# A change to a kernel

A Trainium2 kernel in raw Bass. Each change is traced through the code before it is run; then its result is given, and at the end why.

## The inputs

From the reference program:

~~~python
kernel_name = 'mk_perceiver_d1_seqx_r8_638a38'
~~~

The reference program's inputs, by name, type and shape:

~~~text
x: float32 [128, 32, 256]
ctx_1024: float32 [128, 257, 128]
L0_xattn_Wq: float32 [256, 2048]
L0_xattn_Wk: float32 [128, 2048]
L0_xattn_Wv: float32 [128, 2048]
L0_xattn_Wo: float32 [2048, 256]
L0_xattn_gq: float32 [128]
L0_xattn_gk: float32 [128]
L0_attn_mu_x: float32 [256]
L0_attn_Wx1: float32 [256, 160]
L0_attn_Wx2: float32 [5, 32, 256]
L0_attn_Wr: float32 [256, 128]
L0_attn_Ww1: float32 [256, 64]
L0_attn_Ww2: float32 [64, 128]
L0_attn_bw: float32 [128]
L0_attn_Wk: float32 [256, 128]
L0_attn_Wv: float32 [256, 256]
L0_attn_Wg: float32 [256, 256]
L0_attn_bonus: float32 [32, 4]
L0_attn_gn_w: float32 [8]
L0_attn_gn_b: float32 [8]
L0_attn_Wo: float32 [256, 256]
L0_ffn_w_gate: float32 [1024, 256]
L0_ffn_w_up: float32 [1024, 256]
L0_ffn_w_down: float32 [256, 1024]
~~~

## The kernel

This version passes the check below. Parts that the changes do not touch are left out, as marked.

~~~python
from contextlib import ExitStack
import concourse.bass as bass
from concourse import mybir
F32=mybir.dt.float32; F32R=mybir.dt.float32r; BF16=mybir.dt.bfloat16; I32=mybir.dt.int32
ACT=mybir.ActivationFunctionType; ALU=mybir.AluOpType; AX=mybir.AxisListType
P=128
MAGIC = 12582912.0
EPS = 1e-5
def new_semaphore(nc, held, name):
    held.append(nc.alloc_semaphore(name))
    return held[-1]
def ge(eng, sem, val):
    if isinstance(val, int) and val <= 0: return
    eng.wait_ge(sem, val)
def wait_apart(eng, mark, const, *waits):
    for sem, val in waits:
# ... lines 17 to 26 left out
def key_norms(nc, held, ctx_dram, wk_dram, rk_dram, wq_dram, wv_dram, wo_dram, wq, wk, wv, wo):
    B, SKV, C = ctx_dram.shape
    N = wk_dram.shape[1]
    H = N // P
    GROUPS = B // 4
    HALF = 4 * P
    CH = N // 2
    with ExitStack() as st:
        sb = lambda n, s, d: st.enter_context(nc.sbuf_tensor(n, s, d))
        pb = lambda n, s, d: st.enter_context(nc.psum_tensor(n, s, d))
        sem = lambda n: new_semaphore(nc, held, n)
        ident = sb("kn_ident", [P, P], F32)
# ... lines 39 to 59 left out
        keys = [pb(f"kn_keys{i}", [P, CH], F32) for i in range(3)]
# ... lines 61 to 216 left out
        def _(act):
# ... lines 218 to 223 left out
            def split_rows(m, j, loads):
                s, half = (j // 2) % 2, j % 2
# ... lines 226 to 285 left out
        def _(dve):
# ... lines 287 to 294 left out
            def double_rows(m, j):
                s, half = (j // 2) % 2, j % 2
# ... lines 297 to 308 left out
            def sums(m, j, n):
                kind, k, c = UNITS[n]
                if n == 0 and j % 2 == 0:
                    before = m // 2 - 1 if isinstance(m, int) else sums_g[0]
# ... lines 313 to 322 left out
                col = sums_column(j, k, c)
# ... lines 324 to 368 left out
        def _(pool):
# ... lines 370 to 385 left out
            def inverse_root(g, s, sums, width=8 * H):
# ... lines 387 to 412 left out
PER = 8
def query_norms(nc, held, x_dram, wq, wq_hi, wq_lo, xT_dram, rq_dram):
    B, SQ, DIM = x_dram.shape
    N = wq_hi.shape[2]
    H = N // P
# ... lines 418 to 420 left out
    with ExitStack() as st:
        def sb(n, s, d=F32): return st.enter_context(nc.sbuf_tensor("qn_" + n, s, d))
        def pb(n): return st.enter_context(nc.psum_tensor("qn_" + n, [P, 512], F32))
        def sem(n): return new_semaphore(nc, held, "qn_" + n)
        ident, mhalf = sb("ident", [P, P]), sb("mhalf", [P, H])
        x = [sb(f"x{n}", [P, DIM]) for n in range(4)]
        stats, mv = [sb(f"stats{n}", [P, 6]) for n in range(2)], [sb(f"mv{n}", [P, 2]) for n in range(4)]
        varx, rstd, shift = ([sb(f"{w}{n}", [P, 1]) for n in range(4)] for w in ("varx", "rstd", "shift"))
# ... lines 429 to 437 left out
        ident_ready, const_ready = sem("ident_ready"), sem("const_ready")
# ... lines 439 to 464 left out
        def _(pe):
            def columns(t):
                pe.wait_ge(xln_ready, t + 1)
                ge(pe, xlo_ready, t - 1)
                for a in range(2):
                    mm = pe.transpose(b_col[t % 2][:, a * P:(a + 1) * P], xln[t % 2][:, a * P:(a + 1) * P], ident[:, :])
                mm.then_inc(x_turned, 1)
# ... lines 472 to 567 left out
        def _(pool):
# ... lines 569 to 579 left out
            def inverse_root(t):
                pool.wait_ge(qss_ready, PARTS * (t + 1))
                ge(pool, rq_ready, 2 * t)
                pool.tensor_scalar(ms[:, :], qss[t % 2][:, :], 1.0 / P, 1e-5, ALU.mult, ALU.add).then_inc(rq_ready, 1)
                pool.wait_ge(rq_ready, 2 * t + 1)
                pool.tensor_tensor(rq[:, t, :], ms[:, :], mhalf[:, :], ALU.pow).then_inc(rq_ready, 1)
# ... lines 586 to 596 left out
def cross_attention(nc, held, x_dram, ctx_dram, wq, wk, wv, wo, qk_hi, qk_lo, vo_hi, vo_lo, gq_dram, gk_dram, rk_dram, xT_dram, rq_dram, vs_dram, ps_dram, x1_dram, weights, ident):
    B, SQ, DIM = x_dram.shape
    SKV, C = ctx_dram.shape[1:]
    N = wk.shape[1]
    H = N // P
    SBS = B // PER
    TOK = PER * SQ
# ... lines 604 to 608 left out
    with ExitStack() as st:
        def sb(n, s, d, stack=st): return stack.enter_context(nc.sbuf_tensor("ca_" + n, s, d))
        def pb(n, s, d, stack=st): return stack.enter_context(nc.psum_tensor("ca_" + n, s, d))
        def sem(n): return new_semaphore(nc, held, "ca_" + n)
# ... lines 613 to 709 left out
        xT = [sb(f"xT{n}", [P, 2, 2, TOK], F32R) for n in range(2)]
# ... lines 711 to 732 left out
        const_ready, diag_ready = sem("const_ready"), sem("diag_ready")
# ... lines 734 to 750 left out
        def live(b, n=B):
            return not isinstance(b, int) or 0 <= b < n
# ... lines 753 to 776 left out
        def u_pair(w, odd, n):
            half = slice(n % 2 * 2 * SQ, (n % 2 + 1) * 2 * SQ)
# ... lines 779 to 1022 left out
        def _(dve):
# ... lines 1024 to 1106 left out
            for k in range(H // 2):
                dve.wait_ge(vshi_ready, k + 1)
                ge(dve, vs_stored[k % 2], 32 * (k // 2))
                dve.tensor_tensor(pT_lo[:, k % 2, :], b_p[k % 2][:, :], pT_hi[:, k % 2, :].bitcast(F32), ALU.subtract).then_inc(vslo_ready, 1)
# ... lines 1111 to 1115 left out
        def _(pool):
            const = ident[0:1, 1:2]
            def split_rows(b, bb):
# ... lines 1119 to 1122 left out
                pool.tensor_tensor(row_lo[n][:, :, :], rows[n][:, :, :], row_hi[n][:, :, :].bitcast(F32), ALU.subtract).then_inc(split_ready, 1)
# ... lines 1124 to 1144 left out
            pool.wait_ge(const_ready, 4)
            last_key(0, 0)
            run(pool, slot)
def time_mixing(nc, held, x1_dram, mu_dram, wx1_dram, wx2_dram, wr_dram, ww1_dram, ww2_dram, bw_dram, wk_dram, wv_dram,
                wg_dram, bonus_dram, gw_dram, gb_dram, wo_dram, x2_dram, ff_dram, ff_cols, ff_scale):
    B, SQ, DIM = x1_dram.shape
    NMIX, RLO = wx2_dram.shape[0:2]
    NH, HQK = bonus_dram.shape
    DK, DV, GLO = wr_dram.shape[1], wv_dram.shape[1], ww1_dram.shape[1]
    HV = gw_dram.shape[0]
    F = ff_dram[0].shape[0]
    ST = HQK * HV
    T = 4
    GROUPS = SQ // T
    TOK = T * B
    ORDER = [1, 0, 2, 3, 4]
    with ExitStack() as st:
        def sb(n, s, d=F32): return st.enter_context(nc.sbuf_tensor("tm_" + n, s, d))
        def pb(n, w=512): return st.enter_context(nc.psum_tensor("tm_" + n, [P, w], F32))
        def sem(n): return new_semaphore(nc, held, "tm_" + n)
        ident = sb("ident", [P, P])
        wx1 = sb("wx1", [P, 2, NMIX * RLO])
        wx2, wx2l = sb("wx2", [P, DIM]), sb("wx2l", [RLO, DIM])
        wr, wk, wv, wg = sb("wr", [P, 2, DK]), sb("wk", [P, 2, DK]), sb("wv", [P, 2, DV]), sb("wg", [P, 2, DV])
        ww1, ww2 = sb("ww1", [P, 2, GLO]), sb("ww2", [GLO + 1, DK])
        wo = sb("wo", [P, 2, DIM])
        identb, ones = sb("identb", [P, P], BF16), sb("ones", [P, P])
        part, scale, inv = sb("part", [P, 6]), sb("scale", [P, 3]), sb("inv", [P, 3])
        mu, bonus = sb("mu", [P, 2]), sb("bonus", [P, DK])
# ... lines 1174 to 1176 left out
        junk, xn = sb("junk", [P, T, DIM]), sb("xn", [P, T, DIM])
        total, nmean, ssq, rstd, shiftn = (sb(w, [P, T]) for w in ("total", "nmean", "ssq", "rstd", "shiftn"))
        varx = sb("varx", [P, T])
        xT = [sb(f"xT{n}", [P, 2, B + TOK]) for n in range(2)]
        dT, xp = [sb(f"dT{n}", [P, 2, TOK]) for n in range(2)], sb("xp", [P, 2, TOK])
        z, zl = sb("z", [P, TOK]), sb("zl", [RLO, TOK])
        xm = [sb(f"xm{n}", [P, 2, TOK]) for n in range(NMIX)]
        hT = sb("hT", [GLO + 1, TOK])
# ... lines 1185 to 1187 left out
        sgT = [sb(f"sgT{n}", [P, 2, TOK]) for n in range(2)]
        prod = [sb(f"prod{n}", [P, NH, HV, HQK + 1]) for n in range(T)]
# ... lines 1190 to 1192 left out
        osq = sb("osq", [P, T * DV])
        var, std, ors = (sb(w, [P, T * NH]) for w in ("var", "std", "ors"))
# ... lines 1195 to 1206 stand in the diff
        ident_ready, const_ready = sem("ident_ready"), sem("const_ready")
        xg_loaded, xr_loaded, x2_stored = ([sem(f"{w}{n}") for n in range(2)] for w in ("xg_loaded", "xr_loaded", "x2_stored"))
        sum_ready, nmean_ready, ssq_ready, norm_ready, xn_ready = (sem(n) for n in ("sum_ready", "nmean_ready", "ssq_ready", "norm_ready", "xn_ready"))
        turned, xT_ready, tail_ready, dT_ready, xp_ready = (sem(n) for n in ("turned", "xT_ready", "tail_ready", "dT_ready", "xp_ready"))
        z_filled, z_ready, mix_filled, mix_ready, xm_ready = (sem(n) for n in ("z_filled", "z_ready", "mix_filled", "mix_ready", "xm_ready"))
        h_filled, h_ready = sem("h_filled"), sem("h_ready")
        r_filled, r_taken, k_filled, k_taken, v_filled, v_taken, dec_filled, dec_taken, g_filled, sg_ready = \
            (sem(n) for n in ("r_filled", "r_taken", "k_filled", "k_taken", "v_filled", "v_taken", "dec_filled", "dec_taken", "g_filled", "sg_ready"))
        dec_ready, kv_ready, rku_ready, own_ready, ownv_ready, scan = \
            (sem(n) for n in ("dec_ready", "kv_ready", "rku_ready", "own_ready", "ownv_ready", "scan"))
        osq_ready, var_ready, std_ready, ors_ready, on_ready = (sem(n) for n in ("osq_ready", "var_ready", "std_ready", "ors_ready", "on_ready"))
# ... lines 1218 to 1228 stand in the diff
            def load(j):
# ... lines 1230 to 1239 stand in the diff
                    sp.dma_start(raw[2 * n + h].rearrange("p (r n) -> p r n", r=4),
                                 ff_dram[n].rearrange("(h r p) n -> h p r n", h=2, p=P)[h]).then_inc(raw_loaded[n], 16)
            for h in range(2):
                sp.dma_start(raw[4 + h], ff_dram[2][h * P:(h + 1) * P, :]).then_inc(raw_loaded[2], 16)
            for w, d in ((wr, wr_dram), (wk, wk_dram), (wg, wg_dram), (ww1, ww1_dram), (wo, wo_dram)):
                sp.dma_start(w[:, :, :], d.rearrange("(a p) n -> p a n", p=P)).then_inc(w_loaded, 16)
            sp.dma_start(wx2[:, :], wx2_dram[0:4, :, :].rearrange("n r d -> (n r) d")).then_inc(w_loaded, 16)
            sp.dma_start(wx2l[:, :], wx2_dram[4, :, :]).then_inc(w_loaded, 16)
            sp.dma_start(ww2[0:GLO, :], ww2_dram).then_inc(w_loaded, 16)
            sp.dma_start(ww2[GLO:GLO + 1, :], bw_dram.rearrange("(a n) -> a n", a=1)).then_inc(w_loaded, 16)
            sp.dma_start(bonus[:, :], bonus_dram.rearrange("(a h) k -> a (h k)", a=1).broadcast_to((P, DK))).then_inc(w_loaded, 16)
# ... lines 1251 to 1257 stand in the diff
                sp.dma_start(x2_dram[:, T * j:T * (j + 1), :], x2[n][:, :, :]).then_inc(x2_stored[n], 16)
            load(2)
            load(3)
            load(4)
            for h in range(P // HV):
                for w, d in ((gw, gw_dram), (gb, gb_dram)):
                    sp.dma_start(w[h * HV:(h + 1) * HV, :], d.rearrange("(v a) -> v a", a=1)).then_inc(affine_loaded, 16)
            for j in range(GROUPS):
                if j + 5 < GROUPS:
                    load(j + 5)
                store(j)
            for n in range(2):
                sp.wait_ge(x2_stored[n], 16 * (GROUPS // 2))
        @block.tensor
        def _(pe):
# ... lines 1273 to 1288 stand in the diff
                    mm.then_inc(z_filled, 1)
            def mixing(j, q):
# ... lines 1291 to 1307 stand in the diff
            def hidden(j):
                pe.wait_ge(xm_ready, NM * j + 2)
# ... lines 1310 to 1318 left out
            def receptance(j):
                pe.wait_ge(xm_ready, NM * j + 4)
                freed(j, 1)
                tokens(b_a[1], xm[0], wr).then_inc(r_filled, 1)
            def decay(j):
                pe.wait_ge(h_ready, j + 1)
                for t in range(T):
                    mm = pe.matmul(b_a[0][:, t * DK:(t + 1) * DK], hT[:, t * P:(t + 1) * P], ww2[:, :], start=True, stop=True)
                mm.then_inc(dec_filled, 1)
            def keys(j):
                pe.wait_ge(xm_ready, NM * j + 6)
                pe.wait_ge(r_taken, j + 1)
                tokens(b_a[1], xm[2], wk).then_inc(k_filled, 1)
            def values(j):
                pe.wait_ge(xm_ready, NM * j + 8)
                for half in range(2):
                    pe.wait_ge(k_taken if half else dec_taken, j + 1)
                    for t in range(2):
                        s = slice((2 * half + t) * P, (2 * half + t + 1) * P)
                        for a in range(2):
                            mm = pe.matmul(b_a[half][:, t * DV:(t + 1) * DV], xm[3][:, a, s], wv[:, a, :], start=(a == 0), stop=(a == 1))
                    mm.then_inc(v_filled, 1)
            def gates(j):
# ... lines 1342 to 1347 stand in the diff
            def weight_sums():
# ... lines 1349 to 1371 stand in the diff
                    mm.then_inc(o_turned, 1)
            def output(j):
                pe.wait_ge(oT_ready, 2 * (j + 1))
                for t in range(T):
                    for a in range(2):
                        mm = pe.matmul(b_o[t // 2][:, (t % 2) * DIM:(t % 2 + 1) * DIM], oT[:, a, t * P:(t + 1) * P], wo[:, a, :],
                                       start=(a == 0), stop=(a == 1))
# ... lines 1379 to 1424 stand in the diff
            def sums(j):
                n = j % 2
                act.wait_ge(xg_loaded[n], 16 * (j // 2 + 1))
                ge(act, nmean_ready, j)
                for t in range(T):
                    s = act.activation(junk[:, t, :], xg[n][:, t, :], ACT.Copy, accum_out=total[:, t:t + 1])
# ... lines 1431 to 1438 left out
            def normalise(j):
# ... lines 1440 to 1442 left out
                for t in range(T):
                    s = act.activation(xn[:, t, :], xg[n][:, t, :], ACT.Identity, bias=shiftn[:, t:t + 1], scale=rstd[:, t:t + 1])
                s.then_inc(xn_ready, 1)
            def columns(j):
                n = j % 2
                ge(act, xm_ready, NM * (j - 1))
# ... lines 1449 to 1455 stand in the diff
                    act.activation(xT[1 - n][:, :, 0:B], xT[n][:, :, TOK:TOK + B], ACT.Copy).then_inc(tail_ready, 1)
            def low_rank(j):
                ge(act, mix_filled, NM * j)
                for k, out in enumerate((z[:, :], zl[:, :])):
                    act.wait_ge(z_filled, 2 * j + k + 1)
                    act.activation(out, b_a[k][0:out.shape[0], :], ACT.Tanh).then_inc(z_ready, 1)
# ... lines 1462 to 1467 left out
            def receptance(j):
                act.wait_ge(r_filled, j + 1)
                ge(act, scan, SC * (j - 1))
                ge(act, rku_ready, 2 * (j - 1))
                act.activation(rk[j % 2][:, :, 0:DK], tokens(b_a[1]), ACT.Copy).then_inc(r_taken, 1)
            def decay(j):
                n = j % 2
                act.wait_ge(dec_filled, j + 1)
                act.activation(dec[n][:, :, :], tokens(b_a[0]), ACT.Exp).then_inc(dec_taken, 1)
                act.wait_ge(dec_taken, j + 1)
                act.activation(dec[n][:, :, :], dec[n][:, :, :], ACT.Exp, scale=-1.0).then_inc(dec_ready, 1)
            def keys(j):
                act.wait_ge(k_filled, j + 1)
                ge(act, kv_ready, T * (j - 1))
                act.activation(rk[j % 2][:, :, DK:2 * DK], tokens(b_a[1]), ACT.Copy).then_inc(k_taken, 1)
            def values(j):
                ge(act, ownv_ready, T * (j - 1))
                for half in range(2):
                    act.wait_ge(v_filled, 2 * j + half + 1)
# ... lines 1487 to 1493 stand in the diff
            def affined(j):
                act.wait_ge(affine_loaded, 32 * (P // HV))
                for a in range(2):
                    act.wait_ge(o_turned, 2 * j + a + 1)
                    act.activation(b_o[a][:, :], b_o[a][:, :], ACT.Identity, bias=gb[:, 0:1], scale=gw[:, 0:1]).then_inc(affine, 1)
            def deviation(j):
                act.wait_ge(var_ready, j + 1)
                ge(act, ors_ready, j)
# ... lines 1502 to 1507 stand in the diff
                for a in range(2):
                    act.wait_ge(w_turned, 2 * n + a + 1)
# ... lines 1510 to 1550 stand in the diff
                normalise(j)
                if j == 0:
                    columns(0)
            low_rank(0)
            run(step)
        @block.vector
# ... lines 1557 to 1572 stand in the diff
                    dve.wait_ge(mix_filled, NM * j + 2 * q + a + 1)
                    dve.tensor_tensor(xm[ORDER[q]][:, a, :], b_t[a][:, :], dT[j % 2][:, a, :], ALU.mult).then_inc(mix_ready, 1)
            state = S[:, :].rearrange("p (h v k) -> p h v k", h=NH, k=HQK)
            def per_key(w):
                return w.rearrange("p (h k) -> p h k", k=HQK).unsqueeze(2).broadcast_to((P, NH, HV, HQK))
            def scan_out(j, n, t):
# ... lines 1579 to 1585 stand in the diff
            def scan_in(j, n, t):
                c = SC * j + 4 * t
                dve.wait_ge(scan, c + 1)
# ... lines 1589 to 1594 stand in the diff
                dve.tensor_tensor(state, state, kv[t][:, :, :, :], ALU.add).then_inc(scan, 1)
            def own_weights(j):
                dve.wait_ge(rku_ready, 2 * (j + 1))
                ge(dve, ownv_ready, T * j)
                dve.tensor_reduce(own[:, :, :].rearrange("p t h -> p (t h)"), rku[:, :, :].rearrange("p t (h k) -> p (t h) k", k=HQK),
                                  AX.X, ALU.add).then_inc(own_ready, 1)
            def variance(j):
                dve.wait_ge(osq_ready, j + 1)
                ge(dve, std_ready, j)
                dve.tensor_reduce(var[:, :], osq[:, :].rearrange("p (h v) -> p h v", v=HV), AX.X, ALU.add).then_inc(var_ready, 1)
            def inverse_root(j):
                dve.wait_ge(std_ready, j + 1)
                ge(dve, on_ready, j)
# ... lines 1608 to 1613 stand in the diff
                    dve.tensor_tensor(oT[:, a, :], b_o[a][:, :], sgT[n][:, a, :], ALU.mult).then_inc(oT_ready, 1)
            def residual(j, n):
                dve.wait_ge(xr_loaded[n], 16 * (j // 2 + 1))
                for h in range(2):
                    dve.wait_ge(o_filled, 2 * j + h + 1)
                    dve.tensor_tensor(x2[n][:, 2 * h:2 * h + 2, :].rearrange("p t d -> p (t d)"), b_o[h][:, :],
                                      x2[n][:, 2 * h:2 * h + 2, :].rearrange("p t d -> p (t d)"), ALU.add).then_inc(x2_ready, 1)
            def weight_parts(n):
                dve.wait_ge(raw_loaded[n], 32)
                for h in range(2):
# ... lines 1624 to 1630 stand in the diff
            def weight_values(n):
                dve.wait_ge(inv_ready, 1)
                for k in (2 * n, 2 * n + 1):
                    dve.tensor_scalar(raw[k], raw[k], inv[:, n:n + 1], 1.0, ALU.mult, ALU.min).then_inc(ternary, 1)
                for k in (2 * n, 2 * n + 1):
                    dve.wait_ge(ternary, 6 * n + 1 + k % 2)
# ... lines 1637 to 1700 stand in the diff
            make_identity(pool, ident, ident_ready)
# ... lines 1702 to 1708 stand in the diff
                ge(pool, norm_ready, 3 * j)
                pool.tensor_scalar(nmean[:, :], total[:, :], -1.0 / DIM, None, ALU.mult).then_inc(nmean_ready, 1)
            def inverse_std(j):
                pool.wait_ge(ssq_ready, j + 1)
                pool.tensor_scalar(varx[:, :], ssq[:, :], 1.0 / DIM, 1e-5, ALU.mult, ALU.add).then_inc(norm_ready, 1)
# ... lines 1714 to 1718 left out
            def mixing(j, q):
                for a in range(2):
                    pool.wait_ge(mix_ready, NM * j + 2 * q + a + 1)
                    x = xm[ORDER[q]][:, a, :]
                    pool.tensor_tensor(x, x, xT[j % 2][:, a, B:B + TOK], ALU.add).then_inc(xm_ready, 1)
            def outer(j, t):
                n = j % 2
                pool.wait_ge(v_taken, 2 * j + t // 2 + 1)
                ge(pool, scan, SC * (j - 1) + 4 * (t + 1))
                k_t = rk[n][:, t, DK:2 * DK].rearrange("p (h k) -> p h k", k=HQK).unsqueeze(2).broadcast_to((P, NH, HV, HQK))
                v_t = v[n][:, t, :].rearrange("p (h v) -> p h v", v=HV).unsqueeze(3).broadcast_to((P, NH, HV, HQK))
                pool.tensor_tensor(kv[t][:, :, :, :], k_t, v_t, ALU.mult).then_inc(kv_ready, 1)
            def own_products(j):
                n = j % 2
                pool.wait_ge(k_taken, j + 1)
                ge(pool, own_ready, j)
                pool.tensor_tensor(rku[:, :, :], rk[n][:, :, 0:DK], rk[n][:, :, DK:2 * DK], ALU.mult).then_inc(rku_ready, 1)
                pool.wait_ge(rku_ready, 2 * j + 1)
# ... lines 1737 to 1743 stand in the diff
                                   own[:, t, :].unsqueeze(2).broadcast_to((P, NH, HV)), ALU.mult).then_inc(ownv_ready, 1)
            def normed(j):
                pool.wait_ge(ors_ready, j + 1)
                w = o[j % 2][:, :, :].rearrange("p t (h v) -> p (t h) v", v=HV)
# ... lines 1748 to 1783 stand in the diff
            run(step)
def feed_forward(nc, held, x2_dram, wgT, wuT, wdT, wscale, had_dram, out_dram):
    B, SQ, DIM = x2_dram.shape
    F = wgT.shape[2]
    FC = F // P
    HF = F // 2
    TILES = SQ
    with ExitStack() as st:
        def sb(n, s, d=F32, stack=st): return stack.enter_context(nc.sbuf_tensor("ff_" + n, s, d))
        def pb(n, w=512, stack=st): return stack.enter_context(nc.psum_tensor("ff_" + n, [P, w], F32))
        def sem(n): return new_semaphore(nc, held, "ff_" + n)
        ident = sb("ident", [P, P])
# ... lines 1796 to 1808 left out
        fly = [sb(f"fly{n}", [P, F]) for n in range(2)]
        mid = [sb(f"mid{n}", [P, F]) for n in range(2)]
        flown = [sb(f"flown{n}", [P, F]) for n in range(2)]
        yT, qa2, q2T = sb("yT", [P, F]), sb("qa2", [P, F]), sb("q2T", [P, F], BF16)
        b_x, b_y, b_g, b_u = pb("b_x"), pb("b_y"), pb("b_g"), pb("b_u")
        b_t = [pb(f"b_t{n}") for n in range(2)]
        b_h = pb("b_h", 1024)
        x_col, rot, q_col, delta = b_x[:, 0:DIM], b_y[:, 0:DIM], b_y[:, 0:DIM], b_x[:, 0:DIM]
        had_loaded, id_ready, const_ready, had_ready = (sem(n) for n in ("had_loaded", "id_ready", "const_ready", "had_ready"))
# ... lines 1818 to 1831 left out
        def live(t):
            return not isinstance(t, int) or 0 <= t < TILES
# ... lines 1834 to 1866 left out
        def _(pe):
            def x_columns(t, n):
                pe.wait_ge(x_loaded[n % 4], 16 * ((t - n % 4) // 4 + 1) if isinstance(t, int) else 4 * (t - n % 4) + 16)
                ge(pe, out_ready, t - 5)
                for a in range(2):
                    mm = pe.transpose(x_col[:, a * P:(a + 1) * P], x[n % 4][:, a * P:(a + 1) * P], ident[:, :])
# ... lines 1873 to 1952 left out
        def _(act):
            def gate(t, n, h):
                act.wait_ge(g_filled, 2 * t + h + 1)
                act.wait_ge(quant, QN * t + 5)
                ge(act, hid_ready, 2 * t + h - 1)
                act.activation(sg[h][:, :], b_g[:, :], ACT.Silu, scale=cg[n % 4][:, 0:1]).then_inc(sg_ready, 1)
# ... lines 1959 to 2094 left out
def perceiver_layer(nc, x, ctx, wq, wk, wv, wo, gq, gk, mu, wx1, wx2, wr, ww1, ww2, bw, twk, twv, twg, bonus, gn_w, gn_b, two,
                    w_gate, w_up, w_down, hadamard, out):
    B, SQ, DIM = x.shape
# ... lines 2098 to 2101 left out
    xT = nc.dram_tensor("normed_columns", [B // PER, P, 2, 2, PER * SQ // P, P], F32).ap()
# ... lines 2103 to 2107 left out
    with ExitStack() as st:
        qk_hi, qk_lo = (st.enter_context(nc.sbuf_tensor(n, [P, 2, heads, P], F32R)) for n in ("qk_hi", "qk_lo"))
        vo_hi, vo_lo = (st.enter_context(nc.sbuf_tensor(n, [P, heads, DIM], F32R)) for n in ("vo_hi", "vo_lo"))
        ident = st.enter_context(nc.sbuf_tensor("ca_ident", [P, P], F32))
# ... lines 2112 to 2124 left out
    with ExitStack() as st:
        F = w_gate.shape[0]
# ... lines 2127 to 2153 left out
~~~

## The check

Each version is built for the chip and then run in the instruction-level simulator with its race detector on. The run must end, and the outputs must be finite and agree with the reference within bounds. A version can fail by a data race, a semaphore race, a deadlock, NaN or inf, wrong values, a read of memory that it has not written, or a refusal by the build. The simulator fills memory that was never written with NaN and refuses most reads of bytes that still belong to an earlier tile.

## Change 1, to the kernel above

~~~diff
--- before.py
+++ after.py
@@ -1195,12 +1195,12 @@
         oT = sb("oT", [P, 2, TOK])
         x2 = [sb(f"x2{n}", [P, T, DIM]) for n in range(2)]
         raw = [w.rearrange("p a b -> p (a b)") for w in (x2[0][:, :, :], x2[1][:, :, :], oT[:, :, :], o[1][:, :, :], sgT[1][:, :, :])] + [osq[:, :]]
-        tern = [prod[n // 2][:, :, :, :].rearrange("p h v k -> p (h v k)").bitcast(BF16)[:, (n % 2) * F:(n % 2 + 1) * F] for n in range(6)]
+        tern = [sb(f"tern{h}", [P, F], BF16) for h in range(2)]
         b_t = [pb(f"b_t{n}") for n in range(2)]
         b_a = [pb(f"b_a{n}") for n in range(2)]
         b_o = [pb(f"b_o{n}") for n in range(2)]
         S = pb("S", ST * NH)
-        w_loaded, wv_ready, affine_loaded = sem("w_loaded"), sem("wv_ready"), sem("affine_loaded")
+        first_loaded, w_loaded, wv_ready, affine_loaded = sem("first_loaded"), sem("w_loaded"), sem("wv_ready"), sem("affine_loaded")
         raw_loaded = [sem(f"raw_loaded{n}") for n in range(3)]
         ones_ready, identb_ready, part_ready, sum_filled, scale_ready, inv_ready, ternary, w_turned, cols_ready = \
             (sem(n) for n in ("ones_ready", "identb_ready", "part_ready", "sum_filled", "scale_ready", "inv_ready", "ternary", "w_turned", "cols_ready"))
@@ -1218,11 +1218,11 @@
         o_turned, affine, oT_ready, o_filled, x2_ready = (sem(n) for n in ("o_turned", "affine", "oT_ready", "o_filled", "x2_ready"))
         block = st.enter_context(nc.Block())
         NM, SC = 10, 4 * T
-        WEIGHTS = 14
+        WEIGHTS = 10
         def live(j):
             return 0 <= j < GROUPS
         def run(step):
-            for i in range(-1, GROUPS + 2):
+            for i in range(-1, GROUPS + 1):
                 step(i)
         @block.sync
         def _(sp):
@@ -1230,10 +1230,10 @@
                 ge(sp, xn_ready, j - 1)
                 sp.dma_start(xg[j % 2][:, :, :], x1_dram[:, T * j:T * (j + 1), :]).then_inc(xg_loaded[j % 2], 16)
             load(0)
-            sp.dma_start(wx1[:, :, :], wx1_dram.rearrange("(a p) n -> p a n", p=P)).then_inc(w_loaded, 16)
-            sp.dma_start(wv[:, :, :], wv_dram.rearrange("(a p) n -> p a n", p=P)).then_inc(w_loaded, 16)
+            sp.dma_start(wx1[:, :, :], wx1_dram.rearrange("(a p) n -> p a n", p=P)).then_inc(first_loaded, 16)
+            sp.dma_start(wv[:, :, :], wv_dram.rearrange("(a p) n -> p a n", p=P)).then_inc(first_loaded, 16)
             for a in range(2):
-                sp.dma_start(mu[:, a:a + 1], mu_dram[a * P:(a + 1) * P].rearrange("(p a) -> p a", a=1)).then_inc(w_loaded, 16)
+                sp.dma_start(mu[:, a:a + 1], mu_dram[a * P:(a + 1) * P].rearrange("(p a) -> p a", a=1)).then_inc(first_loaded, 16)
             load(1)
             for n in range(2):
                 for h in range(2):
@@ -1251,7 +1251,7 @@
             def store(j):
                 n = j % 2
                 if j < 2:
-                    sp.wait_ge(ternary, 18)
+                    sp.wait_ge(w_turned, 6)
                 ge(sp, x2_stored[n], 16 * (j // 2))
                 sp.dma_start(x2[n][:, :, :], x1_dram[:, T * j:T * (j + 1), :]).then_inc(xr_loaded[n], 16)
                 sp.wait_ge(x2_ready, 2 * (j + 1))
@@ -1273,16 +1273,21 @@
             pe.wait_ge(ident_ready, 2)
             def columns(j):
                 pe.wait_ge(xn_ready, j + 1)
-                ge(pe, mix_ready, NM * (j - 1) + 2)
+                ge(pe, x2_ready, 2 * (j - 3))
+                if j == 1:
+                    pe.wait_ge(xT_ready, 2)
+                    pe.wait_ge(xp_ready, 2)
+                if j == 2:
+                    pe.wait_ge(cols_ready, 2)
                 for a in range(2):
                     for t in range(T):
-                        mm = pe.transpose(b_t[a][:, t * P:(t + 1) * P], xn[:, t, a * P:(a + 1) * P], ident[:, :])
+                        mm = pe.transpose(b_o[a][:, t * P:(t + 1) * P], xn[:, t, a * P:(a + 1) * P], ident[:, :])
                     mm.then_inc(turned, 1)
             def low_rank(j):
                 pe.wait_ge(xp_ready, 2 * (j + 1))
                 for k, (m0, m1) in enumerate(((0, P), (P, NMIX * RLO))):
                     if j == 1:
-                        pe.wait_ge(z_ready, k + 1)
+                        pe.wait_ge(v_taken, k + 1)
                     ge(pe, sg_ready, 2 * (j - 2) + k + 1)
                     for a in range(2):
                         mm = pe.matmul(b_a[k][0:m1 - m0, :], wx1[:, a, m0:m1], xp[:, a, :], start=(a == 0), stop=(a == 1))
@@ -1291,17 +1296,15 @@
                 c = ORDER[q]
                 if q == 0:
                     pe.wait_ge(z_ready, 2 * (j + 1))
-                if q == 1 and live(j + 1):
-                    pe.wait_ge(xT_ready, 2 * (j + 2))
                 for a in range(2):
                     ge(pe, mix_ready, NM * j + 2 * q + a - 1)
-                    if j == 0:
-                        pe.wait_ge(xT_ready, a + 1)
                     w, zz = (wx2[RLO * c:RLO * (c + 1), a * P:(a + 1) * P], z[RLO * c:RLO * (c + 1), :]) if c < 4 \
                         else (wx2l[:, a * P:(a + 1) * P], zl[:, :])
                     pe.matmul(b_t[a][:, :], w, zz, start=True, stop=True).then_inc(mix_filled, 1)
             def freed(j, k):
-                if live(j + 1):
+                if j == 0:
+                    pe.wait_ge(z_ready, k + 1)
+                elif live(j + 1):
                     pe.wait_ge(z_ready, 2 * (j + 1) + k + 1)
                 else:
                     pe.wait_ge(sg_ready, 2 * (j - 1) + k + 1)
@@ -1342,6 +1345,8 @@
                 pe.wait_ge(xm_ready, NM * (j + 1))
                 for f in range(2):
                     pe.wait_ge(v_taken, 2 * j + f + 1)
+                    if j == 0:
+                        pe.wait_ge(z_ready, f + 3)
                     for a in range(2):
                         mm = pe.matmul(b_a[f][:, :], wg[:, a, f * P:(f + 1) * P], xm[4][:, a, :], start=(a == 0), stop=(a == 1))
                     mm.then_inc(g_filled, 1)
@@ -1349,23 +1354,26 @@
                 pe.wait_ge(ones_ready, 1)
                 pe.wait_ge(part_ready, 6)
                 for h in range(2):
-                    mm = pe.matmul(b_o[0][:, 0:3], ones[:, :], part[:, 3 * h:3 * h + 3], start=(h == 0), stop=(h == 1))
+                    mm = pe.matmul(S[:, 0:3], ones[:, :], part[:, 3 * h:3 * h + 3], start=(h == 0), stop=(h == 1))
                 mm.then_inc(sum_filled, 1)
             def turn_weight(n):
                 pe.wait_ge(identb_ready, 1)
                 pe.wait_ge(scale_ready, 2)
                 pe.wait_ge(ternary, 6 * (n + 1))
+                pe.wait_ge(xT_ready, 4 if n == 0 else 6)
+                pe.wait_ge(xp_ready, 4 if n == 0 else 6)
                 for a in range(2):
                     ge(pe, cols_ready, 2 * (n - 1) + a + 1)
                     out = b_o[a][:, :].bitcast(BF16)
                     for r in range(8):
                         half, col = (r // 4, (r % 4) * DIM + a * P) if n < 2 else (r % 2, (4 * a + r // 2) * P)
-                        mm = pe.transpose(out[:, r * P:(r + 1) * P], tern[2 * n + half][:, col:col + P], identb[:, :])
+                        mm = pe.transpose(out[:, r * P:(r + 1) * P], tern[half][:, col:col + P], identb[:, :])
                     mm.then_inc(w_turned, 1)
             def turn_normed(j):
                 pe.wait_ge(cols_ready, 6)
                 pe.wait_ge(on_ready, j + 1)
-                ge(pe, x2_ready, 2 * j)
+                pe.wait_ge(xT_ready, 2 * min(j + 4, GROUPS))
+                pe.wait_ge(xp_ready, 2 * min(j + 4, GROUPS))
                 for a in range(2):
                     for t in range(T):
                         mm = pe.transpose(b_o[a][:, t * P:(t + 1) * P], o[j % 2][:, t, a * P:(a + 1) * P], ident[:, :])
@@ -1379,46 +1387,53 @@
                     if t % 2:
                         mm.then_inc(o_filled, 1)
             def step(i):
-                now, mixed, back = live(i), live(i + 1), live(i - 2)
+                now, mixed, before = live(i), live(i + 1), live(i - 1)
+                def mix(q):
+                    if mixed:
+                        mixing(i + 1, q)
                 if now:
                     hidden(i)
                     receptance(i)
-                if mixed:
-                    mixing(i + 1, 0)
-                if live(i + 2):
-                    columns(i + 2)
-                if mixed:
-                    mixing(i + 1, 1)
-                if i == -1:
-                    turn_weight(0)
+                if i != 0:
+                    mix(0)
+                    if live(i + 2):
+                        columns(i + 2)
                 if now:
                     decay(i)
                     keys(i)
-                if i == 0:
-                    turn_weight(2)
-                if mixed:
-                    mixing(i + 1, 2)
-                if back:
-                    turn_normed(i - 2)
+                if i != 0:
+                    mix(1)
                 if now:
                     values(i)
-                if mixed:
-                    mixing(i + 1, 3)
-                if back:
-                    output(i - 2)
+                if i == -1:
+                    weight_sums()
+                if i == 0:
+                    low_rank(1)
+                    turn_weight(0)
+                    mix(0)
+                    columns(2)
+                    mix(1)
+                mix(2)
                 if now:
                     gates(i)
-                if mixed:
-                    mixing(i + 1, 4)
-                if live(i + 2):
+                if before:
+                    turn_normed(i - 1)
+                mix(3)
+                if i == 0:
+                    turn_weight(1)
+                mix(4)
+                if before:
+                    output(i - 1)
+                if i > 0 and live(i + 2):
                     low_rank(i + 2)
-                if i == -1:
-                    turn_weight(1)
+                if i == 0:
+                    low_rank(2)
+                    turn_weight(2)
             columns(0)
-            weight_sums()
+            pe.wait_ge(first_loaded, 16 * 4)
+            low_rank(0)
             pe.wait_ge(w_loaded, 16 * WEIGHTS)
             pe.wait_ge(wv_ready, 2)
-            low_rank(0)
             run(step)
         @block.scalar
         def _(act):
@@ -1449,7 +1464,7 @@
                 ge(act, xp_ready, 2 * (j - 1))
                 for a in range(2):
                     act.wait_ge(turned, 2 * j + a + 1)
-                    act.activation(xT[n][:, a, B:B + TOK], b_t[a][:, :], ACT.Copy).then_inc(xT_ready, 1)
+                    act.activation(xT[n][:, a, B:B + TOK], b_o[a][:, :], ACT.Copy).then_inc(xT_ready, 1)
                 if live(j + 1):
                     act.wait_ge(xT_ready, 2 * (j + 1))
                     ge(act, dT_ready, 2 * j)
@@ -1487,7 +1502,6 @@
                     act.activation(v[j % 2][:, 2 * half:2 * half + 2, :].rearrange("p t d -> p (t d)"), b_a[half][:, :], ACT.Copy).then_inc(v_taken, 1)
             def gates(j):
                 ge(act, oT_ready, 2 * (j - 1))
-                act.wait_ge(ternary, 18)
                 for f in range(2):
                     act.wait_ge(g_filled, 2 * j + f + 1)
                     act.activation(sgT[j % 2][:, f, :], b_a[f][:, :], ACT.Silu).then_inc(sg_ready, 1)
@@ -1502,6 +1516,7 @@
                 act.activation(std[:, :], var[:, :], ACT.Sqrt, bias=eps[:, 0:1], scale=1.0 / HV).then_inc(std_ready, 1)
             def scan_squares(j):
                 act.wait_ge(scan, SC * j + SC - 1)
+                act.wait_ge(w_turned, 6)
                 ge(act, var_ready, j)
                 act.activation(osq[:, :], o[j % 2][:, :, :].rearrange("p t d -> p (t d)"), ACT.Square).then_inc(osq_ready, 1)
             def weight_columns(n):
@@ -1510,41 +1525,43 @@
                     out = ff_cols[n][:, a, :] if n < 2 else ff_cols[n][:, 4 * a:4 * a + 4, :].rearrange("p c o -> p (c o)")
                     act.activation(out, b_o[a][:, :].bitcast(BF16), ACT.Copy).then_inc(cols_ready, 1)
             def step(i):
-                now, ahead = live(i), live(i + 3)
+                now, ahead, before = live(i), live(i + 3), live(i - 1)
                 if now:
                     hidden(i)
+                    receptance(i)
                 if ahead:
                     sums(i + 3)
+                if i != 0 and live(i + 2):
+                    columns(i + 2)
                 if now:
-                    receptance(i)
-                if live(i - 2):
-                    deviation(i - 2)
-                if live(i + 2):
-                    columns(i + 2)
+                    decay(i)
+                if before:
+                    scan_squares(i - 1)
+                if now:
+                    keys(i)
                 if ahead:
                     squares(i + 3)
-                if i == -1:
-                    weight_columns(0)
-                if now:
-                    decay(i)
-                    keys(i)
-                if i == 0:
-                    weight_columns(2)
-                if live(i - 2):
-                    affined(i - 2)
                 if now:
                     values(i)
+                if before:
+                    deviation(i - 1)
+                if i == 0:
+                    low_rank(1)
+                    weight_columns(0)
+                    columns(2)
                 if ahead:
                     normalise(i + 3)
                 if now:
                     gates(i)
-                if live(i - 1):
-                    scan_squares(i - 1)
-                if live(i + 2):
+                if before:
+                    affined(i - 1)
+                if i == 0:
+                    weight_columns(1)
+                if i >= 0 and live(i + 2):
                     low_rank(i + 2)
-                if i == -1:
-                    weight_columns(1)
-            act.wait_ge(const_ready, 5)
+                if i == 0:
+                    weight_columns(2)
+            act.wait_ge(const_ready, 4)
             for j in range(2):
                 sums(j)
                 squares(j)
@@ -1557,16 +1574,15 @@
         def _(dve):
             def shift(j):
                 n = j % 2
-                now = xT[n][:, :, B:B + TOK]
-                dve.wait_ge(xT_ready, 2 * j + 2)
                 ge(dve, tail_ready, j)
                 ge(dve, mix_ready, NM * (j - 1))
                 for a in range(2):
-                    dve.tensor_tensor(dT[n][:, a, :], xT[n][:, a, 0:TOK], now[:, a, :], ALU.subtract).then_inc(dT_ready, 1)
+                    dve.wait_ge(xT_ready, 2 * j + a + 1)
+                    dve.tensor_tensor(dT[n][:, a, :], xT[n][:, a, 0:TOK], b_o[a][:, :], ALU.subtract).then_inc(dT_ready, 1)
                 ge(dve, z_filled, 2 * j)
                 for a in range(2):
                     dve.wait_ge(dT_ready, 2 * j + a + 1)
-                    dve.scalar_tensor_tensor(out=xp[:, a, :], in0=dT[n][:, a, :], scalar=mu[:, a:a + 1], in1=now[:, a, :],
+                    dve.scalar_tensor_tensor(out=xp[:, a, :], in0=dT[n][:, a, :], scalar=mu[:, a:a + 1], in1=b_o[a][:, :],
                                              op0=ALU.mult, op1=ALU.add).then_inc(xp_ready, 1)
             def mixing(j, q):
                 for a in range(2):
@@ -1579,7 +1595,6 @@
                 c = SC * j + 4 * t
                 if t == 0:
                     dve.wait_ge(dec_ready, j + 1)
-                    dve.wait_ge(w_turned, 6)
                 ge(dve, scan, c)
                 dve.tensor_tensor(prod[t][:, :, :, 0:HQK], state, per_key(rk[n][:, t, 0:DK]), ALU.mult).then_inc(scan, 1)
                 dve.tensor_tensor(state, state, per_key(dec[n][:, t, :]), ALU.mult).then_inc(scan, 1)
@@ -1589,6 +1604,8 @@
                 dve.wait_ge(ownv_ready, T * j + t + 1)
                 if t == 0:
                     ge(dve, o_turned, 2 * (j - 1))
+                    if j == 1:
+                        dve.wait_ge(w_turned, 6)
                 dve.tensor_reduce(o[n][:, t, :].rearrange("p (h v) -> p h v", v=HV), prod[t][:, :, :, :], AX.X, ALU.add).then_inc(scan, 1)
                 dve.wait_ge(scan, c + 2)
                 dve.wait_ge(kv_ready, T * j + t + 1)
@@ -1608,6 +1625,8 @@
                 dve.reciprocal(ors[:, :], std[:, :]).then_inc(ors_ready, 1)
             def gate(j, n):
                 ge(dve, o_filled, 2 * j)
+                if j == 0:
+                    dve.wait_ge(w_turned, 6)
                 for a in range(2):
                     dve.wait_ge(affine, 2 * j + a + 1)
                     dve.wait_ge(sg_ready, 2 * j + a + 1)
@@ -1624,7 +1643,7 @@
                     dve.tensor_reduce(part[:, 3 * h + n:3 * h + n + 1], raw[2 * n + h], AX.X, ALU.add, apply_absolute_value=True).then_inc(part_ready, 1)
             def weight_scales():
                 dve.wait_ge(sum_filled, 1)
-                dve.tensor_scalar(scale[:, :], b_o[0][:, 0:3], 1.0 / (F * DIM), EPS, ALU.mult, ALU.max).then_inc(scale_ready, 1)
+                dve.tensor_scalar(scale[:, :], S[:, 0:3], 1.0 / (F * DIM), EPS, ALU.mult, ALU.max).then_inc(scale_ready, 1)
                 dve.wait_ge(scale_ready, 1)
                 dve.reciprocal(inv[:, :], scale[:, :]).then_inc(inv_ready, 1)
                 dve.tensor_scalar(ff_scale[:, :], scale[:, :], 1.0 / 127.0, None, ALU.mult).then_inc(scale_ready, 1)
@@ -1637,64 +1656,75 @@
                     dve.tensor_scalar(raw[k], raw[k], -1.0, MAGIC, ALU.max, ALU.add).then_inc(ternary, 1)
                 for k in (2 * n, 2 * n + 1):
                     dve.wait_ge(ternary, 6 * n + 3 + k % 2)
-                    dve.tensor_scalar(tern[k], raw[k], -MAGIC, None, ALU.add).then_inc(ternary, 1)
+                    ge(dve, w_turned, 2 * n)
+                    dve.tensor_scalar(tern[k % 2][:, :], raw[k], -MAGIC, None, ALU.add).then_inc(ternary, 1)
             def step(i):
-                mixed, before, back = live(i + 1), live(i - 1), live(i - 2)
+                now, mixed, before = live(i), live(i + 1), live(i - 1)
                 def mix(q):
                     if mixed:
                         mixing(i + 1, q)
-                def out(t):
-                    if before:
-                        scan_out(i - 1, (i - 1) % 2, t)
-                def into(t):
-                    if before:
-                        scan_in(i - 1, (i - 1) % 2, t)
-                if back:
-                    variance(i - 2)
-                out(0)
-                into(0)
+                def out(j, t):
+                    if live(j):
+                        scan_out(j, j % 2, t)
+                def into(j, t):
+                    if live(j):
+                        scan_in(j, j % 2, t)
+                out(i - 1, 2)
+                into(i - 1, 2)
+                if i != 0:
+                    mix(0)
+                out(i - 1, 3)
+                into(i - 1, 3)
+                if i != 0 and live(i + 2):
+                    shift(i + 2)
+                if before:
+                    variance(i - 1)
+                if i != 0:
+                    mix(1)
+                if i == -1:
+                    weight_parts(1)
+                    weight_parts(2)
+                    weight_scales()
+                    clear_state()
+                if now:
+                    own_weights(i)
+                if before:
+                    inverse_root(i - 1)
+                if i == 0:
+                    weight_values(0)
+                out(i, 0)
+                if i == 0:
+                    mix(0)
+                    shift(2)
+                    mix(1)
+                mix(2)
+                into(i, 0)
+                if before:
+                    gate(i - 1, (i - 1) % 2)
+                mix(3)
+                if i == 0:
+                    weight_values(1)
+                out(i, 1)
+                mix(4)
+                into(i, 1)
                 if i == 0:
                     weight_values(2)
-                mix(0)
-                if back:
-                    inverse_root(i - 2)
-                out(1)
-                if live(i + 2):
-                    shift(i + 2)
-                mix(1)
-                into(1)
-                mix(2)
-                out(2)
-                if back:
-                    gate(i - 2, i % 2)
-                into(2)
-                if i == -1:
-                    weight_values(1)
-                mix(3)
-                out(3)
-                if live(i):
-                    own_weights(i)
-                if back:
-                    residual(i - 2, i % 2)
-                into(3)
-                mix(4)
+                if before:
+                    residual(i - 1, (i - 1) % 2)
+            def clear_state():
+                dve.memset(S[:, :], 0.0).then_inc(const_ready, 1)
             dve.memset(mhalf[:, :], -0.5).then_inc(const_ready, 1)
             dve.memset(eps[:, :], 1e-5).then_inc(const_ready, 1)
             dve.memset(hT[GLO:GLO + 1, :], 1.0).then_inc(const_ready, 1)
-            dve.memset(S[:, :], 0.0).then_inc(const_ready, 1)
             dve.memset(xT[0][:, :, 0:B], 0.0).then_inc(const_ready, 1)
-            for n in range(3):
-                weight_parts(n)
-            dve.wait_ge(w_loaded, 16 * WEIGHTS)
+            weight_parts(0)
+            dve.wait_ge(first_loaded, 16 * 4)
+            shift(0)
             dve.tensor_reduce(vmean[:, :], wv[:, :, :].rearrange("p a (h v) -> p (a h) v", v=HV), AX.X, ALU.add).then_inc(wv_ready, 1)
             dve.wait_ge(wv_ready, 1)
             dve.scalar_tensor_tensor(out=wv[:, :, :].rearrange("p a (h v) -> p (a h) v", v=HV),
                                      in0=vmean[:, :].unsqueeze(2).broadcast_to((P, 2 * NH, HV)), scalar=-1.0 / HV,
                                      in1=wv[:, :, :].rearrange("p a (h v) -> p (a h) v", v=HV), op0=ALU.mult, op1=ALU.add).then_inc(wv_ready, 1)
-            dve.wait_ge(const_ready, 5)
-            shift(0)
-            weight_scales()
-            weight_values(0)
             run(step)
         @block.gpsimd
         def _(pool):
@@ -1702,7 +1732,7 @@
             pool.memset(ones[:, :], 1.0).then_inc(ones_ready, 1)
             pool.wait_ge(ident_ready, 2)
             pool.tensor_copy(identb[:, :], ident[:, :]).then_inc(identb_ready, 1)
-            pool.wait_ge(const_ready, 5)
+            pool.wait_ge(const_ready, 4)
             def mean(j):
                 pool.wait_ge(sum_ready, j + 1)
                 ge(pool, ssq_ready, j)
@@ -1737,7 +1767,6 @@
                 pool.tensor_tensor(rku[:, :, :], rku[:, :, :], bonus[:, :].unsqueeze(1).broadcast_to((P, T, DK)), ALU.mult).then_inc(rku_ready, 1)
             def own_values(j, t):
                 pool.wait_ge(own_ready, j + 1)
-                pool.wait_ge(w_turned, 6)
                 pool.wait_ge(v_taken, 2 * j + t // 2 + 1)
                 ge(pool, scan, SC * (j - 1) + 4 * t + 3)
                 pool.tensor_tensor(prod[t][:, :, :, HQK], v[j % 2][:, t, :].rearrange("p (h v) -> p h v", v=HV),
@@ -1748,36 +1777,39 @@
                 pool.tensor_tensor(w, w, ors[:, :].unsqueeze(2).broadcast_to((P, T * NH, HV)), ALU.mult).then_inc(on_ready, 1)
             def step(i):
                 now, before, mixed = live(i), live(i - 1), live(i + 1)
+                def mix(q):
+                    if mixed:
+                        mixing(i + 1, q)
                 if before:
-                    outer(i - 1, 2)
+                    outer(i - 1, 3)
+                if i != 0:
+                    mix(0)
                 if live(i + 3):
                     mean(i + 3)
-                if mixed:
-                    mixing(i + 1, 0)
-                if live(i - 2):
-                    normed(i - 2)
-                if before:
-                    own_values(i - 1, 2)
-                    own_values(i - 1, 3)
-                    outer(i - 1, 3)
-                if mixed:
-                    mixing(i + 1, 1)
+                if i == -1:
+                    mix(1)
+                if now:
+                    own_products(i)
+                    outer(i, 0)
+                    own_values(i, 0)
                 if live(i + 3):
                     inverse_std(i + 3)
+                if before:
+                    normed(i - 1)
+                if i == 0:
+                    mix(0)
+                if i != -1:
+                    mix(1)
                 if now:
-                    own_products(i)
-                if mixed:
-                    mixing(i + 1, 2)
+                    own_values(i, 1)
+                    outer(i, 1)
+                mix(2)
+                mix(3)
                 if now:
-                    outer(i, 0)
-                if mixed:
-                    mixing(i + 1, 3)
-                if now:
-                    outer(i, 1)
-                    own_values(i, 0)
-                    own_values(i, 1)
-                if mixed:
-                    mixing(i + 1, 4)
+                    own_values(i, 2)
+                    own_values(i, 3)
+                    outer(i, 2)
+                mix(4)
             for j in range(2):
                 mean(j)
                 inverse_std(j)
~~~

### Trace

1. The hunks in the diff's order.
   - Allocation: `tern` moves from slices of `prod` to two new `[P, F]` BF16 tensors. `first_loaded` is added and `WEIGHTS` goes from 14 to 10. `run` stops one trip earlier.
   - sync: wx1, wv and the two mu loads signal `first_loaded`. `store` waits `w_turned` 6.
   - PE: `columns` writes `b_o` instead of `b_t` with new waits. `low_rank`, `mixing`, `freed` and `gates` get other waits. `weight_sums` writes `S`. `turn_weight` reads `tern[half]`. `turn_normed` gets xT/xp waits. `step` is reordered.
   - ACT: `columns` reads `b_o`. `gates` loses its ternary wait and `scan_squares` gains `w_turned` 6. `step` is reordered.
   - DVE: `shift` reads `b_o`. The `w_turned` wait moves from `scan_out` to `scan_in` (j==1) and `gate` (j==0). `weight_scales` reads `S`. `clear_state` and a new `step` appear.
   - Pool: `const_ready` 4, `own_values` loses its `w_turned` wait, and `step` is reordered.

2. Space and load counts. The `ff_dram` view `(h r p)` with h=2, r=4, p=128 gives F = 1024, so `tern` adds 2 × 2 KiB per partition. The total cannot be formed from the printed lines. `first_loaded` gets 1+1+2 = 4 increments of 16, matching `16 * 4`. `w_loaded` gets 5 (wr, wk, wg, ww1, wo) + wx2, wx2l, two ww2, bonus = 10. This agrees with `WEIGHTS = 10`.

3. Can the constants be read early? DVE issues mhalf, eps, hT and xT[0] memsets, which is 4 increments. ACT and Pool wait for 4. The fifth comes from `clear_state`, and nobody waits for it. `scan_out(0,...,0)` reads S on DVE after `weight_values(0)`, whose wait `dve.wait_ge(ternary, ...)` is for a DVE instruction issued later than the memset. The Trainium skill states that the VectorE queue is strict FIFO, so that wait covers the memset.

4. S as scratch. PE writes S[:, 0:3] and signals `sum_filled`. DVE waits for it, reads, then waits `scale_ready` 1 before going on to the memset. PE never writes S again, so the bank is handed over cleanly.

5. Aliases of `raw`. x2[0] and x2[1] are overwritten after `sp.wait_ge(w_turned, 6)`. oT is written by `gate(0)` after `w_turned` 6, and o[1] in `scan_in` j=1, t=0 after `w_turned` 6. osq is written after the new wait in `scan_squares`. sgT[1] is written by ACT `gates(1)`, after `weight_columns(2)` has waited `w_turned` 2*2+a+1, up to 6. `prod` has no alias any more, so the removed waits in `own_values` and `scan_out` go with it.

6. `tern` reuse. `ge(dve, w_turned, 2 * n)` lets weight n write only after weight n-1 has been turned: 2, then 4. PE reads after `ternary` 6(n+1). The two directions are both closed.

7. Does ACT collide with DVE on `b_o[a]` in columns/shift? ACT copies `b_o[a]` and increments `xT_ready`. DVE waits `xT_ready, 2 * j + a + 1` per half before its first read. Each bank is read by one engine at a time. Operand legality: each DVE instruction has one PSUM tensor, with dT and xT in SBUF.

8. Trips -1 and 0 for progress.
   - At i=-1, PE does mix(0), columns(1) (xT 2, xp 2 from shift(0)), mix(1), weight_sums and mix(2..4). DVE does mix(0), shift(1), mix(1), parts 1 and 2, scales (sum_filled) and mix(2..4). The orders agree.
   - At i=0, PE goes through values(0), low_rank(1), turn_weight(0), mix(0), columns(2), mix(1), mix(2), gates(0), mix(3), turn_weight(1), mix(4), low_rank(2), turn_weight(2).
   - DVE does weight_values(0), out(0,0), mix(0), shift(2), mix(1), mix(2), into, mix(3), values(1), out(0,1), mix(4), into(0,1), values(2).
   - ACT does low_rank(1), weight_columns(0), columns(2), normalise(3), gates(0), weight_columns(1), low_rank(2), weight_columns(2). No cycle shows.

9. Successive owners of `b_o`.
   - columns(0) → columns(1): waits xT 2 and xp 2.
   - columns(1) → turn_weight(0): waits xT 4 and xp 4.
   - turn_weight(0) → columns(2): `if j == 2: pe.wait_ge(cols_ready, 2)`.
   - columns(2) → turn_weight(1): waits xT 6 and xp 6.
   - turn_weight(1) → turn_weight(2): waits cols_ready 3 and 4.
   - turn_weight(2) → columns(3), at i=1: the waits are `xn_ready` 4 and `ge(pe, x2_ready, 2 * (j - 3))`, which has value 0 and emits nothing. The j==1 and j==2 branches do not apply. Who orders it behind ACT's `weight_columns(2)` reads, which raise cols_ready to 5 and 6?

10. Test the indirect routes for columns(3).
    - `xn_ready` 4 comes from `normalise(3)`, which ACT issues before gates(0), ahead of `weight_columns(2)`.
    - PE's `hidden(1)` waits xm_ready 12 and, through `freed`, z_ready. `receptance(1)` waits xm_ready 14 and z_ready 2*2+1+1 = 6.
    - `mixing(2, 0)` waits z_ready 6 and mix_ready 19 and 20. z_ready 6 is the second Tanh of `low_rank(2)`, one call before `weight_columns(2)` on ACT.
    - xm_ready 14 and mix_ready 20 come from Pool and DVE work of mixing(1,...), with no link to that later ACT read.
    - `decay(1)` waits h_ready 2, produced by ACT `hidden(1)` after `weight_columns(2)`, but PE issues it after columns(3). `turn_normed(0)` has `cols_ready` 6, also later.
    - Part of `hidden` is left out, so it is not counted. The printed lines give no order.

11. Consequence. PE signals w_turned 5 and 6, then issues only hidden(1), receptance(1) and mixing(2,0) before transposing xn into the same `b_o[0]` and `b_o[1]`. ACT may still be reading them as BF16 into `ff_cols[2]`. This is an unordered read and write of one PSUM bank. The Trainium skill also says that PE-write against ScalarE-read on one bank and quadrant is a collision.

12. Remaining places. columns(4) waits x2_ready 2, which follows turn_normed(0) and output(0). `turn_normed(j)` waits xT and xp for min(j+4, GROUPS), matching columns(j+3) issued just before. At i=GROUPS, the last trip, PE, DVE and ACT all finish group GROUPS-1. `low_rank(1)` has v_taken k+1, and `gates(0)` has z_ready 3 and 4, which protect b_a.

13. Weighing: deadlock, uninitialised reads and illegal operands found no support. The one open hand-over is turn_weight(2)/weight_columns(2) to columns(3) on `b_o`. It has no ordering on any printed path, and the race detector should report it before any value comparison. The forecast is a data race. The doubt left is an unseen wait in `hidden`.

Verdict before the run: it fails with a data race (chance of passing: 14 in 100).

### Result

The version failed with a data race.

~~~text
PsumBankConflict: PSUM bank conflict (core 0): PE WRITE(tm_b_o0) and the earlier Activation READ(tm_b_o0) both use PSUM bank 4, partitions 0-31, and nothing orders them: the earlier instruction is Activation instruction #2079 and engine PE is only synchronized with Activation instructions through #2078.
Prior Instruction I-16373 : ACT Activation wait:S[tm_w_turned]>=5 out=[dt.bfloat16@ff_cols2_set:[[2048, 128], [1, 1024]]] in=[dt.bfloat16@tm_b_o0_set:[[1024, 128], [1, 1024]], 0, 1, 0] func=ActivationFunctionType.Copy  update:S[tm_cols_ready]++1
Current Instruction I-15551 :  PE Matmult wait:S[tm_xn_ready]>=4 out=[dt.float32@tm_b_o0_set:[[512, 128], [1, 128]]] in=[dt.float32@tm_ident_set:[[128, 128], [1, 128]], dt.float32@tm_xn_set:[[1024, 128], [1, 128]]] start_tensor_calc=True stop_tensor_calc=True is_transpose=True tile_size=(128, 128) tile_position=(0, 0) 
~~~

## Trying a fix

Steps 9 to 11 found this fault. The PE transpose into tm_b_o0 waiting tm_xn_ready>=4 is columns(3); the Activation copy waiting tm_w_turned>=5, instruction #2079, is weight_columns(2), while PE knows only #2078. columns(3) must wait until both final copies raise cols_ready to 6.

~~~diff
--- before.py
+++ after.py
@@ -1280,4 +1280,6 @@
                 if j == 2:
                     pe.wait_ge(cols_ready, 2)
+                if j == 3:
+                    pe.wait_ge(cols_ready, 6)
                 for a in range(2):
                     for t in range(T):
~~~

Count 6 covers both ACT reads from weight_columns(2) before either bank is transposed into. It cannot close a cycle: PE issues turn_weight(2) before columns(3), and ACT issues weight_columns(2) before columns(3). Later columns wait x2_ready for residual(j-4), and turn_normed waits the matching xT_ready and xp_ready counts. No memory is added. The remaining risk is a later hand-over that the first message hid, especially one resting on left-out lines. Chance of passing: 84 in 100.

The patched version passed the check.

The pass confirms that the wait for `cols_ready` 6 orders `columns(3)` and closes no cycle in the simulator; the patched version was not run on a chip. The patch cures the fault and keeps the whole change. It gives up one small overlap: the transposes into `b_o[0]` need only count 5, yet wait for both reads.

## Why change 1 failed

The deciding rule, from the message and the Trainium skill's PSUM page, is that two engines on one bank and quadrant need an order. Before change 1, `columns` wrote `b_t`, and `turn_normed` waited for `cols_ready` 6 before reusing `b_o`. A chip is harmed too: an overlapping TensorE write and ScalarE read raises `PSUM_COLLISION` and can spoil the read, and the transposes could overwrite weights not yet copied. How often they would overlap was not run.

The trace in hindsight. The forecast of a data race was right. Steps 9 to 11 decided it: the owners of `b_o` in turn, then every wait ahead of `columns(3)`.

Step 10 relied on left-out lines for `freed` inside `hidden` and for the ACT producer of `h_ready`. The message settles the doubt about an unseen wait, since it shows that the PE had no order behind the ACT read. The patched version's pass agrees with steps 8 and 12, which found no cycle and no other open hand-over.

To carry over. When a change moves a producer onto PSUM banks that setup work also uses, list the owners of each bank in issue order and check that every new write is ordered after the previous owner's last read, by its own wait or by an earlier one. Include the first trip after the setup, where a steady-state wait such as `2 * (j - 3)` is still 0.
